# DLRM tower: embedding lookups, pairwise feature dot products and a three-layer MLP

A Trainium2 kernel in raw Bass, and a series of changes to it. Each change is traced through the code, then its result is given.

The kernel works through the batch in units of 256 samples. Gathered tables come in by indirect DMA and are transposed on the tensor engine. Held tables are split into f32r high and low parts and multiplied by one-hot matrices that the vector engine builds. Pairwise products of the features go through `ps_gram` and a DRAM scratch into `z`, and the MLP of unit `i - 1` runs interleaved with unit `i`, with the last two units finished after the loop. Each engine has its own program, and only semaphore counts order them, including where buffers share addresses, such as `held_raw` with `held_l` and the `late` buffers with `hot`.

## The inputs

The reference program's inputs, by name, type and shape:

~~~text
r_dense_x: float32 [2048, 128]
ids: int32 [2048, 26]
tbl_0: float32 [1250, 128]
tbl_1: float32 [1250, 128]
tbl_2: float32 [1000, 128]
tbl_3: float32 [1000, 128]
tbl_4: float32 [1000, 128]
tbl_5: float32 [1000, 128]
tbl_6: float32 [1250, 128]
tbl_7: float32 [125000, 128]
tbl_8: float32 [12500, 128]
tbl_9: float32 [1000, 128]
tbl_10: float32 [1250, 128]
tbl_11: float32 [12500, 128]
tbl_12: float32 [1000, 128]
tbl_13: float32 [1250, 128]
tbl_14: float32 [12500, 128]
tbl_15: float32 [1250, 128]
tbl_16: float32 [12500, 128]
tbl_17: float32 [1000, 128]
tbl_18: float32 [12500, 128]
tbl_19: float32 [12500, 128]
tbl_20: float32 [12500, 128]
tbl_21: float32 [1000, 128]
tbl_22: float32 [1250, 128]
tbl_23: float32 [1250, 128]
tbl_24: float32 [1000, 128]
tbl_25: float32 [1000, 128]
W_top1: float32 [479, 512]
b_top1: float32 [512]
W_top2: float32 [512, 256]
b_top2: float32 [256]
W_top3: float32 [256, 1]
~~~

## The kernel

This version passes the check below.

~~~python
import concourse.bass as bass
from concourse import mybir
from contextlib import ExitStack
import math
def diagonals(features):
    wide = features - 1
    half = wide // 2
    short = (half - 1) // 3
    split = 2 * short + 1
    first = [1, short + 1, split + 1]
    rest = [(half + 1, 0, half), (split, 0, half), (split, half, half)]
    return [[(n * wide, first[c] + n, 0, wide) for n in range(short)] + [(short * wide, *rest[c])] for c in range(3)]
def pairs(features):
    out = []
    for chunk in diagonals(features):
        for _, d, first, rows in chunk:
            for i in range(first, first + rows):
                a, b = i, i + d
                if b >= features:
                    a, b = i + 1, b - features
                out.append((min(a, b), max(a, b)))
    return out
def dlrm_tower_kernel(nc, x_t, ids_g, ids_h, gathered, held, w1, b1, w2, b2, w3, out):
    fp32 = mybir.dt.float32
    f32r = mybir.dt.float32r
    i32 = mybir.dt.int32
    u32 = mybir.dt.uint32
    ALU = mybir.AluOpType
    ACT = mybir.ActivationFunctionType
    UC = x_t.shape[1]
    UNITS, NH = ids_h.shape[0], ids_h.shape[1] // UC
    D = gathered[0].shape[1]
    B = UNITS * UC
    NG = len(gathered)
    F = NG + 1 + NH
    DENSE = NG
    TILE = 128
    UNIT = UC // TILE
    S = 4
    SIDES = 2
    PAIR = S // SIDES
    M = PAIR * F
    SIDE = 128 // SIDES
    FR = F + 1
    ROWS_UP = SIDE * (SIDES - 1) + M + 1
    BANK = 512
    GB = 8
    BATCHES = UC // S // GB
    HALF = BATCHES // UNIT
    GROUPS = UC // S
    PAIRS = F * (F - 1) // 2
    ZC = 3
    ZR = PAIRS // ZC
    CHUNKS = diagonals(F)
    H1, H2 = w1.shape[1], w2.shape[1]
    N1, N2 = H1 // 128, H2 // 128
    HR = held.shape[0]
    HC = held.shape[1] // (NH * D)
    PIECES = 2
    PC = HC // PIECES
    SLOTS = NH
    PER_ROW = 2
    AHEAD = 2
    BANKS = [(f, min(4, NG - f)) for f in range(0, NG, 4)]
    NB = len(BANKS)
    NP = -(-NH // 2)
    RING = 3
    GRING = 2
    assert UNIT == 2 and N1 == 4 and N2 == 2 and NH % 2 == 0
    assert ZC * ZR == PAIRS and HR == 128 and PC * PIECES == HC and NH % PER_ROW == 0 and GB * M <= BANK
    def merged(*spans):
        at = [(start + (end - start) * (n + 0.5) / len(steps), m, n, step)
              for m, (steps, start, end) in enumerate(spans) for n, step in enumerate(steps)]
        return [step for *_, step in sorted(at)]
    HELD_BACK = [("l1", n) for n in range(N1)] + [("l2", n) for n in range(N2)]
    def steps(later, last=False):
        rows = [("rows", w) for w in range(UNIT * NB)]
        tables = [("held", o) for o in range(NH)]
        gram = [("gram", b) for b in range(BATCHES)]
        z = [("z", c) for c in range(ZC)] if later else []
        l1 = [("l1", n) for n in range(N1)] if later and not last else []
        l2 = [("l2", n) for n in range(N2)] + [("weigh", 0)] if later and not last else []
        l3 = [("l3", 0)] if later and not last else []
        following = [("next hot", (o, q)) for o in range(2) for q in range(PIECES)]
        found = []
        for step in merged((rows[:NB], 0.05, 0.8), (tables, 0, 1), ([("dense", 0)], 0.6, 0.8), (z, 0.58, 0.64),
                           (l1, 0.74, 1)):
            found.append(step)
            if step[0] == "held" and step[1] + 2 < NH:
                found += [("hot", (step[1] + 2, q)) for q in range(PIECES)]
        found += merged((rows[NB:], 0, 1), (gram[:HALF], 0.1, 1), (l2, 0, 0.7), (following[:PIECES], 0, 1))
        return found + [("parts", 0)] + merged((gram[HALF:], 0, 1), (l3, 0, 0.1), (following[PIECES:], 0, 1))
    def is_last(j):
        return j == UNITS - 1
    order = steps(False)
    ring = [(kind, k if kind == "rows" else k // 2) for kind, k in order
            if kind == "rows" or (kind == "held" and k % 2 == 0)]
    NE = len(ring)
    place = {bank: e for e, bank in enumerate(ring)}
    copies = [("dense", 0) if kind == "dense" else (kind, k) if kind == "rows" else (kind, k // 2) for kind, k in order
              if kind in ("rows", "dense") or (kind == "held" and k % 2 == 1)]
    def by_vector(kind, k):
        return False
    act_nth = {c: n for n, c in enumerate(c for c in copies if not by_vector(*c))}
    dve_nth = {c: n for n, c in enumerate(c for c in copies if by_vector(*c))}
    NA, NV = len(act_nth), len(dve_nth)
    def products_by_vector(b):
        return False
    GV = sum(products_by_vector(b) for b in range(BATCHES))
    GA = BATCHES - GV
    ctx = ExitStack()
    with ctx:
        placed_at = {}
        def sb(name, shape, dt):
            placed_at[name] = -(-nc.sbuf_base // 32) * 32
            return ctx.enter_context(nc.sbuf_tensor(name, shape, dt))
        def sem(name):
            return ctx.enter_context(nc.semaphore(name))
        gram = sb("gram", [ROWS_UP, PAIR, F, GROUPS], fp32)
        z_h = sb("z_h", [ZR, ZC, UC], f32r)
        z_l = sb("z_l", [ZR, ZC, UC], f32r)
        h1_h = sb("h1_h", [128, N1, UC], f32r)
        h1_x = sb("h1_x", [128, 2, UC], fp32)
        h2 = nc.alloc_sbuf_tensor_at("h2", [128, N2, UC], fp32, offset=placed_at["z_h"])
        y = nc.alloc_sbuf_tensor_at("y", [1, UC], fp32, offset=placed_at["h1_x"])
        def raw_and_low(name, shape, raw_shape=None, raw_name=None):
            low = sb(name, shape, f32r)
            return nc.alloc_sbuf_tensor_at(raw_name or name[:-1] + "raw", raw_shape or shape, fp32,
                                           offset=placed_at[name]), low
        idx = sb("idx", [128, B // TILE, NG], i32)
        emb = sb("emb", [128, UNIT, NG, D], fp32)
        z_raw, h1_l = raw_and_low("h1_l", [128, N1, UC], [ZR, ZC, UC], "z_raw")
        dense = sb("dense", [128, UC], fp32)
        ident = sb("ident", [128, 128], fp32)
        row_ids = sb("row_ids", [HR, HC], i32)
        ids_row = sb("ids_row", [128, SLOTS, UC], i32)
        hot = sb("hot", [HR, 2, HC, UC], f32r)
        late = {}
        late_at = placed_at["hot"]
        for name, shape, dt in (("z_raw", [ZR, ZC, UC], fp32), ("z_h", [ZR, ZC, UC], f32r), ("z_l", [ZR, ZC, UC], f32r),
                                ("den_h", [128, S, GROUPS], f32r), ("den_l", [128, S, GROUPS], f32r),
                                ("weigh", [128, 2, UC], fp32), ("y", [1, UC], fp32)):
            late[name] = nc.alloc_sbuf_tensor_at("late_" + name, shape, dt, offset=late_at)
            late_at += 4 * math.prod(shape[1:])
        assert late_at <= placed_at["hot"] + 4 * 2 * HC * UC
        held_h = sb("held_h", [HR, NH, HC, D], f32r)
        held_raw, held_l = raw_and_low("held_l", [HR, NH, HC, D])
        feat = sb("feat", [128, UC, F], fp32)
        feat_v = feat[:, :, :].rearrange("d b f -> d f b")
        den_h = sb("den_h", [128, S, GROUPS], f32r)
        den_l = sb("den_l", [128, S, GROUPS], f32r)
        w1z_h = sb("w1z_h", [ZR, ZC, H1], f32r)
        w1z_raw, w1z_l = raw_and_low("w1z_l", [ZR, ZC, H1])
        w1d_h = sb("w1d_h", [128, H1], f32r)
        w1d_raw, w1d_l = raw_and_low("w1d_l", [128, H1])
        w2_h = sb("w2_h", [128, N1, H2], f32r)
        w2_raw, w2_l = raw_and_low("w2_l", [128, N1, H2])
        w3_sb = sb("w3_sb", [128, N2], fp32)
        ones = sb("ones", [128, 1], fp32)
        b1_sb = sb("b1_sb", [128, N1], fp32)
        b2_sb = sb("b2_sb", [128, N2], fp32)
        weight_parts = [tuple(w[:, c, :] for w in (w1z_raw, w1z_h, w1z_l)) for c in range(ZC)]
        weight_parts += [tuple(w[:] for w in (w1d_raw, w1d_h, w1d_l))]
        weight_parts += [tuple(w[:, c:c + 2, :] for w in (w2_raw, w2_h, w2_l)) for c in range(0, N1, 2)]
        NW = len(weight_parts)
        products_dram = nc.dram_tensor("products_dram", [2, S, FR, F, GROUPS], fp32)
        def ps(name, shape):
            return ctx.enter_context(nc.psum_tensor(name, shape, fp32))
        ps_feat = ps("ps_feat", [128, RING, BANK])
        ps_gram = ps("ps_gram", [128, GRING, BANK])
        ps_mix = ps("ps_mix", [128, 2, BANK])
        ps_rows = ps("ps_rows", [128, 1, BANK])
        row_nums = ps_rows[0:HR, 0, 0:HC].bitcast(i32)
        first_ids_in = sem("first_ids_in")
        other_ids_in = sem("other_ids_in")
        rows_in = [[sem(f"rows_in{h}_{w}") for w in range(NB)] for h in range(UNIT)]
        ids_row_in = [sem(f"ids_row_in{p}") for p in range(NH // PER_ROW)]
        dense_in = sem("dense_in")
        held_in = [sem(f"held_in{o}") for o in range(NH)]
        weights_in = sem("weights_in")
        small_in = sem("small_in")
        cleared = sem("cleared")
        numbered = sem("numbered")
        rows_numbered = sem("rows_numbered")
        held_high = sem("held_high")
        held_split = sem("held_split")
        w_high = sem("w_high")
        w_split = sem("w_split")
        hot_made = sem("hot_made")
        hot_used = sem("hot_used")
        rows_full = sem("rows_full")
        held_full = sem("held_full")
        act_out = sem("act_out")
        dve_out = sem("dve_out")
        gram_done = sem("gram_done")
        gram_act = sem("gram_act")
        gram_dve = sem("gram_dve")
        gram_stored = sem("gram_stored")
        dense_high = sem("dense_high")
        dense_low = sem("dense_low")
        z_in = [sem(f"z_in{c}") for c in range(ZC)]
        z_high = sem("z_high")
        z_low = sem("z_low")
        l1_done = sem("l1_done")
        h1_full = sem("h1_full")
        h1_high = sem("h1_high")
        h1_low = sem("h1_low")
        l2_done = sem("l2_done")
        h2_made = sem("h2_made")
        first_weighed = sem("first_weighed")
        weighed = sem("weighed")
        l3_done = sem("l3_done")
        y_made = sem("y_made")
        y_out = sem("y_out")
        block = ctx.enter_context(nc.Block())
        def reached(eng, s, value):
            if value > 0:
                eng.wait_ge(s, value)
        def copied_out(eng, i, *bank):
            if bank in dve_nth:
                reached(eng, dve_out, i * NV + dve_nth[bank] + 1)
            else:
                reached(eng, act_out, i * NA + act_nth[bank] + 1)
        last_bank = {("l1", 0): (ps_feat, 0), ("l1", 1): (ps_feat, 1), ("l1", 2): (ps_feat, 2), ("l1", 3): (ps_gram, 0),
                     ("l2", 0): (ps_gram, 1), ("l2", 1): (ps_mix, 1), ("l3", 0): (ps_rows, 0)}
        mix = {("l1", 0): 0, ("l1", 1): 1, ("l1", 2): 0, ("l1", 3): 1, ("l2", 0): 0, ("l2", 1): 1, ("l3", 0): 0}
        def bank_of(j, kind, k):
            bank, slot = last_bank[kind, k] if is_last(j) else (ps_mix, mix[kind, k])
            return bank[:, slot, 0:UC]
        def products_out(eng, nth):
            if nth < 0:
                return
            i, b = nth // BATCHES, nth % BATCHES
            if products_by_vector(b):
                reached(eng, gram_dve, i * GV + sum(products_by_vector(c) for c in range(b + 1)))
            else:
                reached(eng, gram_act, i * GA + sum(not products_by_vector(c) for c in range(b + 1)))
        def products_copy(i, b):
            src = ps_gram[0:ROWS_UP, (i * BATCHES + b) % GRING, 0:GB * M].rearrange("p (g c) -> p c g", g=GB)
            return gram[:, :, :, b * GB:(b + 1) * GB].rearrange("p s j g -> p (s j) g"), src
        def slot_of(i, bank):
            return (i * NE + place[bank]) % RING
        def feature_bank(i, kind, k):
            if kind == "rows":
                h, (first, n) = k // NB, BANKS[k % NB]
                src = ps_feat[:, slot_of(i, (kind, k)), 0:n * TILE].rearrange("d (f b) -> d f b", f=n)
                return src, slice(first, first + n), slice(h * TILE, (h + 1) * TILE)
            if kind == "held":
                src = ps_feat[:, slot_of(i, (kind, k)), 0:2 * UC].rearrange("d (f b) -> d f b", f=2)
                return src, slice(DENSE + 1 + 2 * k, DENSE + 3 + 2 * k), slice(0, UC)
            return dense[:].unsqueeze(1), slice(DENSE, DENSE + 1), slice(0, UC)
        def z_of(j):
            return (late["z_raw"], late["z_h"], late["z_l"]) if is_last(j) else (z_raw, z_h, z_l)
        def dense_of(j):
            return (late["den_h"], late["den_l"]) if is_last(j) else (den_h, den_l)
        def weigh_of(j):
            return late["weigh"] if j == UNITS - 2 else h1_x
        def y_of(j):
            return late["y"] if j == UNITS - 2 else y
        def dense_cols():
            return dense[:].rearrange("d (g s) -> d s g", s=S)
        def load_table(eng, o):
            eng.dma_start(held_raw[:, o, :, :], held[:, o * HC * D:(o + 1) * HC * D].rearrange("p (c d) -> p c d", c=HC)
                          ).then_inc(held_in[o], 16)
        def store_products(eng, i, which):
            for s in which:
                side, within = divmod(s, PAIR)
                row = side * SIDE + within * F
                eng.dma_start(products_dram[i % 2, s, :, :, :], gram[row:row + FR, within, :, :]).then_inc(gram_stored, 16)
        def load_pairs(eng, i, which):
            for c, chunk in enumerate(CHUNKS):
                for p, d, row, rows in chunk[which]:
                    at = (i % 2) * S * FR * F * GROUPS + (row * (F + 1) + d) * GROUPS
                    eng.dma_start(z_of(i)[0][p:p + rows, c, :],
                                  bass.AP(products_dram, at, [[(F + 1) * GROUPS, rows], [FR * F * GROUPS, S], [1, GROUPS]])
                                  ).then_inc(z_in[c], 16)
        @block.sync
        def _(sp):
            def weights():
                for c in range(ZC):
                    sp.dma_start(w1z_raw[:, c, :], w1[c * ZR:(c + 1) * ZR, :]).then_inc(weights_in, 16)
                sp.dma_start(w1d_raw[:], w1[PAIRS:PAIRS + D, :]).then_inc(weights_in, 16)
                sp.dma_start(w2_raw[:], w2.rearrange("(c p) n -> p c n", p=128)).then_inc(weights_in, 16)
                sp.dma_start(w3_sb[:], w3[:, :]).then_inc(small_in, 16)
                sp.dma_start(b1_sb[:], b1[:, :]).then_inc(small_in, 16)
                sp.dma_start(b2_sb[:], b2[:, :]).then_inc(small_in, 16)
            def load_dense(i):
                reached(sp, dense_low, i)
                sp.dma_start(dense[:], x_t[i * D:(i + 1) * D, :]).then_inc(dense_in, 16)
            def load_ids_rows(i, p):
                reached(sp, hot_made, ((i - 1) * NH + (p + 1) * PER_ROW) * PIECES)
                sp.dma_start(ids_row[:, p * PER_ROW:(p + 1) * PER_ROW, :].rearrange("q o b -> q (o b)"),
                             ids_h[i:i + 1, p * PER_ROW * UC:(p + 1) * PER_ROW * UC].to_broadcast([128, PER_ROW * UC])
                             ).then_inc(ids_row_in[p], 16)
            def products_through_dram(i):
                sp.wait_ge(gram_act, (i + 1) * GA)
                reached(sp, gram_dve, (i + 1) * GV)
                store_products(sp, i, range(S // 2) if is_last(i) else range(S))
                sp.wait_ge(gram_stored, (i + 1) * S * 16)
                if is_last(i):
                    sp.wait_ge(hot_used, UNITS * NH)
                else:
                    reached(sp, l2_done, i * N2)
                load_pairs(sp, i, slice(0, 3) if is_last(i) else slice(None))
            def store_y(j):
                sp.wait_ge(y_made, j + 1)
                sp.dma_start(out[:, j * UC:(j + 1) * UC], y_of(j)[:]).then_inc(y_out, 16)
            sp.dma_start(idx[:, 0:UNIT, :], ids_g[:, 0:UNIT, :]).then_inc(first_ids_in, 16)
            load_ids_rows(0, 0)
            sp.wait_ge(held_in[0], 16)
            for o in range(AHEAD, NH):
                if o % PER_ROW == 0:
                    load_ids_rows(0, o // PER_ROW)
                load_table(sp, o)
                if o == AHEAD:
                    sp.dma_start(idx[:, UNIT:, :], ids_g[:, UNIT:, :]).then_inc(other_ids_in, 16)
            load_dense(0)
            for i in range(UNITS):
                if i == 0:
                    weights()
                if not is_last(i):
                    for p in range(NH // PER_ROW):
                        load_ids_rows(i + 1, p)
                    load_dense(i + 1)
                if i > 0 and not is_last(i):
                    store_y(i - 1)
                products_through_dram(i)
            store_y(UNITS - 2)
            store_y(UNITS - 1)
            sp.wait_ge(y_out, 16 * UNITS)
        @block.gpsimd
        def _(pool):
            nc.gpsimd.iota(row_ids[:], pattern=[[1, HC]], base=0, channel_multiplier=HC).then_inc(numbered, 1)
            pool.wait_ge(cleared, 1)
            nc.gpsimd.affine_select(out=ident[:], in_=ident[:], compare_op=ALU.not_equal, fill=1.0, base=0,
                                    pattern=[[-1, 128]], channel_multiplier=1).then_inc(numbered, 1)
            def gather(i):
                for h in range(UNIT):
                    for w, (first, count) in enumerate(BANKS):
                        reached(pool, rows_full, (i - 1) * UNIT * NB + h * NB + w + 1)
                        for f in range(first, first + count):
                            table = gathered[f]
                            pool.indirect_dma_start(
                                emb[:, h, f, :], None, table,
                                bass.IndirectOffsetOnAxis(
                                    ap=idx[:, i * UNIT + h, f:f + 1].bitcast(u32), axis=0),
                            ).then_inc(rows_in[h][w], 16)
            pool.wait_ge(first_ids_in, 16)
            gather(0)
            pool.wait_ge(other_ids_in, 16)
            for i in range(1, UNITS):
                gather(i)
        @block.tensor
        def _(pe):
            def bank_free(i, bank):
                nth = i * NE + place[bank] - RING
                if nth >= 0:
                    copied_out(pe, nth // NE, *ring[nth % NE])
            def rows(i, k):
                h, w = k // NB, k % NB
                first, count = BANKS[w]
                bank_free(i, ("rows", k))
                pe.wait_ge(rows_in[h][w], 16 * count * (i + 1))
                for f in range(count):
                    ins = nc.tensor.transpose(ps_feat[:, slot_of(i, ("rows", k)), f * TILE:(f + 1) * TILE],
                                              emb[:, h, first + f, :], ident[:])
                ins.then_inc(rows_full, 1)
            def table(i, o):
                n = i * NH + o
                if o % 2 == 0:
                    bank_free(i, ("held", o // 2))
                if i == 0:
                    pe.wait_ge(held_split, o + 1)
                dst = ps_feat[:, slot_of(i, ("held", o // 2)), (o % 2) * UC:(o % 2 + 1) * UC]
                for c in range(HC):
                    if c % PC == 0:
                        pe.wait_ge(hot_made, n * PIECES + c // PC + 1)
                    nc.tensor.matmul(dst, held_h[:, o, c, :], hot[:, n % 2, c, :], start=c == 0, stop=False)
                    ins = nc.tensor.matmul(dst, held_l[:, o, c, :], hot[:, n % 2, c, :], start=False, stop=c == HC - 1)
                ins.then_inc(hot_used, 1)
            def products(i, b):
                if b % HALF == 0:
                    h = b // HALF
                    tile = [c for c in copies if c[0] != "rows" or c[1] // NB <= h]
                    for out_of, count, nths in ((act_out, NA, act_nth), (dve_out, NV, dve_nth)):
                        mine = [nths[c] for c in tile if c in nths]
                        if mine:
                            pe.wait_ge(out_of, i * count + max(mine) + 1)
                nth = i * BATCHES + b
                products_out(pe, nth - GRING)
                for g in range(GB):
                    for side in range(SIDES):
                        b0 = (b * GB + g) * S + side * PAIR
                        two = feat[:, b0:b0 + PAIR, :].rearrange("d s f -> d (s f)")
                        ins = nc.tensor.matmul(ps_gram[side * SIDE:side * SIDE + M, nth % GRING, g * M:(g + 1) * M],
                                               two, two, start=True, stop=True)
                ins.then_inc(gram_done, 1)
            def three(w_high, w_low, v_high, v_low):
                return [(w_high, v_high), (w_high, v_low), (w_low, v_high)]
            def l2_terms(k, c):
                n = slice(k * 128, (k + 1) * 128)
                return three(w2_h[:, c, n], w2_l[:, c, n], h1_h[:, c, :], h1_l[:, c, :])
            def l1_chunk(j, k, c):
                n = slice(k * 128, (k + 1) * 128)
                if c == 0:
                    terms = three(w1d_h[:, n], w1d_l[:, n], *(part[:, :, :] for part in dense_of(j)))
                else:
                    terms = three(w1z_h[:, c - 1, n], w1z_l[:, c - 1, n], *(part[:, c - 1, :] for part in z_of(j)[1:]))
                for m, term in enumerate(terms):
                    ins = nc.tensor.matmul(bank_of(j, "l1", k), *term, start=c == 0 and m == 0,
                                           stop=c == ZC and m == 2)
                if c == ZC:
                    ins.then_inc(l1_done, 1)
            def mix_free(j, kind, k):
                if kind == "l1" and k == 0:
                    reached(pe, y_made, j)
                elif kind == "l1" and k == 1:
                    reached(pe, h2_made, j * N2)
                elif kind == "l1":
                    pe.wait_ge(h1_high, j * N1 + k - 1)
                elif kind == "l2":
                    pe.wait_ge(h1_high, j * N1 + 3 + k)
                else:
                    pe.wait_ge(h2_made, j * N2 + 1)
            def later(j, kind, k):
                if not is_last(j):
                    mix_free(j, kind, k)
                if kind == "l1":
                    if k == 0:
                        pe.wait_ge(dense_low, j + 1)
                        pe.wait_ge(w_split, NW)
                    for c in range(ZC + 1):
                        if k == 0 and c > 0:
                            pe.wait_ge(z_low, j * ZC + c)
                        l1_chunk(j, k, c)
                elif kind == "l2":
                    for c in range(N1 - 1):
                        if k == 0:
                            pe.wait_ge(h1_low, j * N1 + c + 1)
                        for m, term in enumerate(l2_terms(k, c)):
                            nc.tensor.matmul(bank_of(j, "l2", k), *term, start=c == 0 and m == 0, stop=False)
                    if k == N2 - 1:
                        pe.wait_ge(h1_low, (j + 1) * N1)
                        for other in range(N2):
                            for m, term in enumerate(l2_terms(other, N1 - 1)):
                                ins = nc.tensor.matmul(bank_of(j, "l2", other), *term, start=False, stop=m == 2)
                            ins.then_inc(l2_done, 1)
                elif kind == "l3" and is_last(j):
                    o = bank_of(j, kind, k)
                    for c in range(N2):
                        pe.wait_ge(h2_made, j * N2 + c + 1)
                        ins = nc.tensor.matmul(o[0:1, :], w3_sb[:, c:c + 1], h2[:, c, :], start=c == 0, stop=c == N2 - 1)
                    ins.then_inc(l3_done, 1)
                elif kind == "l3":
                    pe.wait_ge(weighed, j + 1)
                    nc.tensor.matmul(bank_of(j, kind, k)[0:1, :], ones[:], weigh_of(j)[:, 1, :], start=True, stop=True
                                     ).then_inc(l3_done, 1)
            def unit(i):
                for kind, k in steps(i > 0, is_last(i)):
                    if kind == "rows":
                        rows(i, k)
                    elif kind == "held":
                        table(i, k)
                    elif kind == "gram":
                        products(i, k)
                    elif kind in ("l1", "l2", "l3"):
                        later(i - 1, kind, k)
            pe.wait_ge(numbered, 2)
            pe.wait_ge(cleared, 3)
            unit(0)
            pe.wait_ge(small_in, 48)
            for i in range(1, UNITS):
                unit(i)
            j = UNITS - 1
            for kind, k in HELD_BACK:
                later(j - 1, kind, k)
            products_out(pe, (j + 1) * BATCHES - 1)
            products_out(pe, (j + 1) * BATCHES - 2)
            pe.wait_ge(dense_low, j + 1)
            for n in range(N1):
                l1_chunk(j, n, 0)
            for c in range(ZC):
                pe.wait_ge(z_low, j * ZC + c + 1)
                for n in range(N1):
                    l1_chunk(j, n, c + 1)
            later(j - 1, "l3", 0)
            pe.wait_ge(h2_made, j * N2)
            for n in range(N2):
                later(j, "l2", n)
            later(j, "l3", 0)
        @block.scalar
        def _(act):
            def table_high(o):
                act.wait_ge(held_in[o], 16)
                nc.scalar.copy(held_h[:, o, :, :], held_raw[:, o, :, :]).then_inc(held_high, 1)
            def weights_high(n):
                if n == 0:
                    act.wait_ge(weights_in, 16 * (ZC + 2))
                raw, high, _ = weight_parts[n]
                nc.scalar.copy(high, raw).then_inc(w_high, 1)
            def features(i, kind, k):
                if (kind, k) not in act_nth:
                    return
                if kind == "dense":
                    act.wait_ge(dense_in, 16 * (i + 1))
                    reached(act, gram_done, i * BATCHES)
                elif kind == "rows":
                    act.wait_ge(rows_full, i * UNIT * NB + k + 1)
                else:
                    act.wait_ge(hot_used, i * NH + 2 * k + 2)
                src, f, b = feature_bank(i, kind, k)
                nc.scalar.copy(feat_v[:, f, b], src).then_inc(act_out, 1)
            def dense_part(i):
                if is_last(i):
                    act.wait_ge(hot_used, UNITS * NH)
                else:
                    reached(act, l1_done, i * N1)
                nc.scalar.copy(dense_of(i)[0][:], dense_cols()).then_inc(dense_high, 1)
            def products(i, b):
                if products_by_vector(b):
                    return
                if b < 2:
                    reached(act, gram_stored, i * S * 16)
                act.wait_ge(gram_done, i * BATCHES + b + 1)
                nc.scalar.copy(*products_copy(i, b)).then_inc(gram_act, 1)
            def later(j, kind, k):
                if kind == "z":
                    act.wait_ge(z_in[k], 16 * len(CHUNKS[k]) * (j + 1))
                    if not is_last(j):
                        reached(act, l1_done, j * N1)
                        reached(act, weighed, j)
                    raw, high, _ = z_of(j)
                    nc.scalar.copy(high[:, k, :], raw[:, k, :]).then_inc(z_high, 1)
                elif kind == "l1":
                    act.wait_ge(h1_full, j * N1 + k + 1)
                    nc.scalar.activation(h1_h[:, k, :], bank_of(j, kind, k), ACT.Relu, bias=b1_sb[:, k:k + 1]
                                         ).then_inc(h1_high, 1)
                elif kind == "l2" and k == N2 - 1:
                    for n in range(N2):
                        act.wait_ge(l2_done, j * N2 + n + 1)
                        nc.scalar.activation(h2[:, n, :], bank_of(j, "l2", n), ACT.Relu,
                                             bias=b2_sb[:, n:n + 1]).then_inc(h2_made, 1)
            def unit(i):
                for kind, k in steps(i > 0, is_last(i)):
                    if kind in ("rows", "dense"):
                        features(i, kind, k)
                    elif kind == "held" and k % 2 == 1:
                        features(i, kind, k // 2)
                    elif kind == "gram":
                        products(i, k)
                        if i == 0 and k == 0:
                            for n in range(NW):
                                weights_high(n)
                    elif kind == "parts":
                        dense_part(i)
                    elif kind in ("z", "l1", "l2"):
                        later(i - 1, kind, k)
                    elif kind == "hot" and k[1] == 0 and i == 0 and k[0] + 1 < NH:
                        table_high(k[0] + 1)
            for o in range(AHEAD):
                load_table(act, o)
            act.wait_ge(cleared, 2)
            nc.scalar.copy(h1_x[:, 1, 0:1], ones[:])
            for o in range(3):
                table_high(o)
            unit(0)
            act.wait_ge(small_in, 48)
            for i in range(1, UNITS):
                unit(i)
            act.wait_ge(gram_act, UNITS * GA)
            reached(act, gram_dve, UNITS * GV)
            store_products(act, UNITS - 1, range(S // 2, S))
            for kind, k in HELD_BACK:
                if kind == "l1":
                    later(UNITS - 2, kind, k)
            act.wait_ge(gram_stored, UNITS * S * 16)
            load_pairs(act, UNITS - 1, slice(3, None))
            later(UNITS - 2, "l2", N2 - 1)
            for c in range(ZC):
                later(UNITS - 1, "z", c)
            for n in range(N1):
                later(UNITS - 1, "l1", n)
            later(UNITS - 1, "l2", N2 - 1)
        @block.vector
        def _(dve):
            nc.vector.memset(ident[:], 0.0).then_inc(cleared, 1)
            nc.vector.memset(ones[:], 1.0).then_inc(cleared, 1)
            nc.vector.memset(ps_gram[:], 0.0).then_inc(cleared, 1)
            def table_low(o):
                dve.wait_ge(held_high, o + 1)
                nc.vector.tensor_tensor(held_l[:, o, :, :], held_raw[:, o, :, :], held_h[:, o, :, :].bitcast(fp32),
                                        ALU.subtract).then_inc(held_split, 1)
            def weights_low(n):
                dve.wait_ge(w_high, n + 1)
                raw, high, low = weight_parts[n]
                nc.vector.tensor_tensor(low, raw, high.bitcast(fp32), ALU.subtract).then_inc(w_split, 1)
            def one_hot(i, o, q):
                n = i * NH + o
                if q == 0:
                    dve.wait_ge(ids_row_in[o // PER_ROW], 16 * (i + 1))
                    reached(dve, hot_used, n - 1)
                chunks = slice(q * PC, (q + 1) * PC)
                nc.vector.tensor_tensor(hot[:, n % 2, chunks, :],
                                        bass.AP(ids_row, (n % SLOTS) * UC, [[SLOTS * UC, HR], [0, PC], [1, UC]]),
                                        row_nums[:, chunks].unsqueeze(2).to_broadcast([HR, PC, UC]),
                                        ALU.is_equal).then_inc(hot_made, 1)
            def features(i, kind, k):
                if (kind, k) not in dve_nth:
                    return
                dve.wait_ge(rows_full, i * UNIT * NB + k + 1)
                src, f, b = feature_bank(i, kind, k)
                nc.vector.tensor_copy(feat_v[:, f, b], src).then_inc(dve_out, 1)
            def dense_part(i):
                dve.wait_ge(dense_high, i + 1)
                high, low = dense_of(i)
                nc.vector.tensor_tensor(low[:], dense_cols(), high[:].bitcast(fp32), ALU.subtract
                                        ).then_inc(dense_low, 1)
            def products(i, b):
                if not products_by_vector(b):
                    return
                if b < 2:
                    reached(dve, gram_stored, i * S * 16)
                dve.wait_ge(gram_done, i * BATCHES + b + 1)
                nc.vector.tensor_copy(*products_copy(i, b)).then_inc(gram_dve, 1)
            def weigh(j):
                dve.wait_ge(h2_made, (j + 1) * N2)
                to = weigh_of(j)
                nc.vector.tensor_scalar(to[:, 0, :], h2[:, 0, :], w3_sb[:, 0:1], None, ALU.mult
                                        ).then_inc(first_weighed, 1)
                dve.wait_ge(first_weighed, j + 1)
                nc.vector.scalar_tensor_tensor(to[:, 1, :], h2[:, 1, :], w3_sb[:, 1:2], to[:, 0, :],
                                               ALU.mult, ALU.add).then_inc(weighed, 1)
            def h1_lower(j, k):
                dve.wait_ge(h1_high, j * N1 + k + 1)
                dve.wait_ge(h1_full, j * N1 + k + 1)
                nc.vector.tensor_tensor(h1_l[:, k, :], h1_x[:, k % 2, :], h1_h[:, k, :].bitcast(fp32),
                                        ALU.subtract).then_inc(h1_low, 1)
            def later(j, kind, k):
                if kind == "z":
                    dve.wait_ge(z_high, j * ZC + k + 1)
                    raw, high, low = z_of(j)
                    nc.vector.tensor_tensor(low[:, k, :], raw[:, k, :], high[:, k, :].bitcast(fp32),
                                            ALU.subtract).then_inc(z_low, 1)
                elif kind == "l1":
                    dve.wait_ge(l1_done, j * N1 + k + 1)
                    if k == 0:
                        reached(dve, y_out, 16 * min(j, UNITS - 2))
                    if k >= 2:
                        dve.wait_ge(h1_low, j * N1 + k - 1)
                    nc.vector.tensor_scalar(h1_x[:, k % 2, :], bank_of(j, kind, k), b1_sb[:, k:k + 1], 0.0, ALU.add, ALU.max
                                            ).then_inc(h1_full, 1)
                    if k >= 1:
                        h1_lower(j, k - 1)
                    if k == N1 - 1:
                        h1_lower(j, k)
                elif kind == "weigh":
                    dve.wait_ge(h1_low, (j + 1) * N1)
                    weigh(j)
                elif kind == "l3":
                    dve.wait_ge(l3_done, j + 1)
                    nc.vector.tensor_copy(y_of(j)[:].rearrange("o (g s) -> o s g", s=S),
                                          bank_of(j, kind, k)[0:1, :].rearrange("o (s g) -> o s g", s=S)).then_inc(y_made, 1)
            def unit(i):
                for kind, k in steps(i > 0, is_last(i)):
                    if kind == "hot":
                        if i == 0 and k[1] == 0:
                            table_low(k[0])
                        one_hot(i, *k)
                        if i == 1 and k[1] == PIECES - 1 and k[0] - 2 < NW:
                            weights_low(k[0] - 2)
                    elif kind == "next hot":
                        if not is_last(i):
                            one_hot(i + 1, *k)
                    elif kind in ("rows", "dense"):
                        features(i, kind, k)
                    elif kind == "parts":
                        dense_part(i)
                    elif kind == "gram":
                        products(i, k)
                    elif kind in ("z", "l1", "weigh", "l3"):
                        later(i - 1, kind, k)
            dve.wait_ge(numbered, 1)
            nc.vector.tensor_copy(row_nums, row_ids[:]).then_inc(rows_numbered, 1)
            dve.wait_ge(rows_numbered, 1)
            for o in range(2):
                for q in range(PIECES):
                    one_hot(0, o, q)
                table_low(o)
            unit(0)
            dve.wait_ge(small_in, 48)
            for i in range(1, UNITS):
                unit(i)
            for kind, k in HELD_BACK:
                if kind == "l1":
                    later(UNITS - 2, kind, k)
            for c in range(ZC):
                later(UNITS - 1, "z", c)
            later(UNITS - 2, "weigh", 0)
            for n in range(N1):
                later(UNITS - 1, "l1", n)
            later(UNITS - 2, "l3", 0)
            later(UNITS - 1, "l3", 0)
SAMPLES = 256
HELD = 10
def kernel(**inputs):
    import numpy as _np
    import concourse.bacc as _bacc
    from concourse import mybir as _mybir
    from concourse.bass_utils import run_bass_kernel_spmd as _run
    lay = {name: _np.asarray(a) for name, a in inputs.items()}
    nt = lay["ids"].shape[1]
    fewest = min(lay[f"tbl_{t}"].shape[0] for t in range(nt))
    held = [t for t in range(nt) if lay[f"tbl_{t}"].shape[0] == fewest][:HELD]
    gathered = [t for t in range(nt) if t not in held]
    place = gathered + [nt] + held
    row = {}
    for a in range(nt + 1):
        for b in range(a + 1, nt + 1):
            row[a, b] = len(row)
    order = [row[tuple(sorted((place[a], place[b])))] for a, b in pairs(nt + 1)]
    order += list(range(len(row), lay["W_top1"].shape[0]))
    assert sorted(order) == list(range(lay["W_top1"].shape[0]))
    lay["W_top1"] = lay["W_top1"][order]
    lay["ids_h"] = lay["ids"][:, held].reshape(-1, SAMPLES, HELD).transpose(0, 2, 1).reshape(-1, HELD * SAMPLES)
    short = -fewest % 128
    lay["held"] = _np.concatenate([_np.pad(lay.pop(f"tbl_{t}"), ((0, short), (0, 0))).reshape(128, -1) for t in held], 1)
    lay["ids"] = lay["ids"][:, gathered].reshape(-1, 128, len(gathered)).transpose(1, 0, 2)
    dim = lay["r_dense_x"].shape[1]
    lay["dense_t"] = lay.pop("r_dense_x").reshape(-1, SAMPLES, dim).transpose(0, 2, 1).reshape(-1, SAMPLES)
    for name in ("b_top1", "b_top2", "W_top3"):
        lay[name] = lay[name].reshape(-1, 128).T
    nc = _bacc.Bacc("TRN2", target_bir_lowering=False, num_devices=1)
    arrays, ap = {}, {}
    for name, a in lay.items():
        a = _np.ascontiguousarray(a)
        arrays[f"in_{name}"] = a
        ap[name] = nc.dram_tensor(f"in_{name}", a.shape, _mybir.dt.from_np(a.dtype), kind="ExternalInput").ap()
    rows = lay["ids_h"].shape[0] * SAMPLES
    out = nc.dram_tensor("out_y", (1, rows), _mybir.dt.float32, kind="ExternalOutput").ap()
    dlrm_tower_kernel(nc, ap["dense_t"], ap["ids"], ap["ids_h"], [ap[f"tbl_{t}"] for t in gathered],
                      ap["held"], ap["W_top1"], ap["b_top1"], ap["W_top2"],
                      ap["b_top2"], ap["W_top3"], out)
    r = _run(nc, [arrays], core_ids=[0])
    return r.results[0]["out_y"].reshape(rows, 1)
~~~

## The check

Each version is built for the chip and then run in the instruction-level simulator with its race detector on. The run must end, and the outputs must be finite and agree with the reference within bounds. A version can fail by a data race (a PSUM bank conflict among them), a semaphore race, a deadlock, NaN or inf, wrong values, a read of memory that it has not written, or a refusal by the build. The simulator fills memory that was never written with NaN and refuses most reads of bytes that still belong to an earlier tile.

## Change 1, to the kernel above

~~~diff
--- before.py
+++ after.py
@@ -61,6 +61,7 @@
     SLOTS = NH
     PER_ROW = 2
     AHEAD = 2
+    DIRECT = 2
     BANKS = [(f, min(4, NG - f)) for f in range(0, NG, 4)]
     NB = len(BANKS)
     NP = -(-NH // 2)
@@ -170,6 +171,7 @@
         ps_gram = ps("ps_gram", [128, GRING, BANK])
         ps_mix = ps("ps_mix", [128, 2, BANK])
         ps_rows = ps("ps_rows", [128, 1, BANK])
+        ps_raw = [banks[0:HR, :, :].rearrange("p n d -> p (n d)") for banks in (ps_mix, ps_gram)]
         row_nums = ps_rows[0:HR, 0, 0:HC].bitcast(i32)
         first_ids_in = sem("first_ids_in")
         other_ids_in = sem("other_ids_in")
@@ -184,6 +186,7 @@
         rows_numbered = sem("rows_numbered")
         held_high = sem("held_high")
         held_split = sem("held_split")
+        raw_copied = sem("raw_copied")
         w_high = sem("w_high")
         w_split = sem("w_split")
         hot_made = sem("hot_made")
@@ -380,6 +383,8 @@
                 ins.then_inc(hot_used, 1)
             def products(i, b):
                 if b % HALF == 0:
+                    if i == 0:
+                        pe.wait_ge(held_split, NH)
                     h = b // HALF
                     tile = [c for c in copies if c[0] != "rows" or c[1] // NB <= h]
                     for out_of, count, nths in ((act_out, NA, act_nth), (dve_out, NV, dve_nth)):
@@ -490,6 +495,11 @@
             later(j, "l3", 0)
         @block.scalar
         def _(act):
+            def table_raw(o):
+                if o - 2 >= DIRECT:
+                    act.wait_ge(held_split, o - 1)
+                act.wait_ge(held_in[o], 16)
+                nc.scalar.copy(ps_raw[o % 2], held_raw[:, o, :, :].rearrange("p c d -> p (c d)")).then_inc(raw_copied, 1)
             def table_high(o):
                 act.wait_ge(held_in[o], 16)
                 nc.scalar.copy(held_h[:, o, :, :], held_raw[:, o, :, :]).then_inc(held_high, 1)
@@ -557,12 +567,15 @@
                         later(i - 1, kind, k)
                     elif kind == "hot" and k[1] == 0 and i == 0 and k[0] + 1 < NH:
                         table_high(k[0] + 1)
+                        table_raw(k[0] + 1)
             for o in range(AHEAD):
                 load_table(act, o)
-            act.wait_ge(cleared, 2)
+            act.wait_ge(cleared, 3)
             nc.scalar.copy(h1_x[:, 1, 0:1], ones[:])
             for o in range(3):
                 table_high(o)
+                if o >= DIRECT:
+                    table_raw(o)
             unit(0)
             act.wait_ge(small_in, 48)
             for i in range(1, UNITS):
@@ -588,8 +601,14 @@
             nc.vector.memset(ps_gram[:], 0.0).then_inc(cleared, 1)
             def table_low(o):
                 dve.wait_ge(held_high, o + 1)
-                nc.vector.tensor_tensor(held_l[:, o, :, :], held_raw[:, o, :, :], held_h[:, o, :, :].bitcast(fp32),
-                                        ALU.subtract).then_inc(held_split, 1)
+                if o < DIRECT:
+                    nc.vector.tensor_tensor(held_l[:, o, :, :], held_raw[:, o, :, :], held_h[:, o, :, :].bitcast(fp32),
+                                            ALU.subtract).then_inc(held_split, 1)
+                else:
+                    dve.wait_ge(raw_copied, o - DIRECT + 1)
+                    nc.vector.tensor_tensor(held_l[:, o, :, :].rearrange("p c d -> p (c d)"), ps_raw[o % 2],
+                                            held_h[:, o, :, :].rearrange("p c d -> p (c d)").bitcast(fp32),
+                                            ALU.subtract).then_inc(held_split, 1)
             def weights_low(n):
                 dve.wait_ge(w_high, n + 1)
                 raw, high, low = weight_parts[n]
~~~

The change stages raw tables from `DIRECT` on in `ps_mix` and `ps_gram` for `table_low` to read, and raises scalar's opening wait on `cleared` to 3. Two things are to be checked: whether each `table_raw` write follows the memset and the last `table_low` read of the same banks, and whether tensor's first write into those banks follows `table_low`'s last read.

`table_raw(o)` runs for o = 2 to 9, even tables into `ps_mix` and odd ones into `ps_gram`. The memset of `ps_gram` is the third increment of `cleared`, and `act.wait_ge(cleared, 3)` stands before every copy. `ps_mix` has no earlier user. Tables 2 and 3 are the first copies into their banks. From table 4 on, the copy waits for `held_split` of o - 1, the count that `table_low(o - 2)`, the previous reader of those banks, gives. In return `table_low(o)` waits for `raw_copied` of o - 1, given by `table_raw(o)` itself, so `held_raw` has been read before `held_l` overwrites it.

Until `products(0, 0)`, tensor writes only `ps_feat`. There it waits for `held_split` of NH = 10, the count of `table_low(9)`, and `ps_gram` is written after that. The staged tables replace the memset's zeros in the rows of `ps_gram` that the matmuls do not write; `products_copy` carries those rows into `gram`, but they hold finite values and `load_pairs` takes no element from them. `ps_mix` is first written by `later(0, ...)` in `unit(1)`, further on in the same program. The wait closes no circle: `table_raw(9)` and `table_low(9)` sit behind `held` steps 6 and 7, before any `gram` step, and wait on no `gram_done`.

Verdict: it passes the check.

Result: the version passed the check.

## Change 2, on top of change 1

~~~diff
--- before.py
+++ after.py
@@ -574,8 +574,6 @@
             nc.scalar.copy(h1_x[:, 1, 0:1], ones[:])
             for o in range(3):
                 table_high(o)
-                if o >= DIRECT:
-                    table_raw(o)
             unit(0)
             act.wait_ge(small_in, 48)
             for i in range(1, UNITS):
@@ -601,14 +599,8 @@
             nc.vector.memset(ps_gram[:], 0.0).then_inc(cleared, 1)
             def table_low(o):
                 dve.wait_ge(held_high, o + 1)
-                if o < DIRECT:
-                    nc.vector.tensor_tensor(held_l[:, o, :, :], held_raw[:, o, :, :], held_h[:, o, :, :].bitcast(fp32),
-                                            ALU.subtract).then_inc(held_split, 1)
-                else:
-                    dve.wait_ge(raw_copied, o - DIRECT + 1)
-                    nc.vector.tensor_tensor(held_l[:, o, :, :].rearrange("p c d -> p (c d)"), ps_raw[o % 2],
-                                            held_h[:, o, :, :].rearrange("p c d -> p (c d)").bitcast(fp32),
-                                            ALU.subtract).then_inc(held_split, 1)
+                nc.vector.tensor_tensor(held_l[:, o, :, :], held_raw[:, o, :, :], held_h[:, o, :, :].bitcast(fp32),
+                                        ALU.subtract).then_inc(held_split, 1)
             def weights_low(n):
                 dve.wait_ge(w_high, n + 1)
                 raw, high, low = weight_parts[n]
~~~

The change drops the `table_raw` call before `unit(0)` and makes `table_low` subtract from `held_raw` for every table, without waiting on `raw_copied`. Two things are to be checked: whether each remaining `table_raw` has finished reading `held_raw` before `table_low` writes `held_l` at the same addresses, and whether those copies into `ps_raw` finish before tensor writes the same banks.

`held_raw` and `held_l` share one address, table by table. At `("hot", (2, 0))` scalar issues `table_high(3)` and then `table_raw(3)`, which reads `held_raw[:, 3]`. With o - 2 = 1 below `DIRECT`, that copy takes no wait on `held_split`. Vector's `table_low(3)` waits for `held_high` of 4. The fourth count comes from `table_high(3)`, the instruction in front of the copy, and `raw_copied` is no longer waited on. As soon as `table_high(3)` completes, vector may write `held_l[:, 3]` over the bytes that `table_raw(3)` is still reading. No wait orders that read before the write, so the two race.

Tensor's `products(0, 0)` waits for `act_out` up to the copy of `("held", 4)`. Scalar issues that copy at `held` step 9, after `table_raw(9)` at `("hot", (8, 0))`, and the Trainium skill (PSUM — Partial Sum Buffer) states that ScalarE's queue is strict FIFO. All staging copies therefore precede tensor's writes to `ps_gram` and, in `unit(1)`, to `ps_mix`. The second place holds; the race on `held_l` decides.

Verdict: it fails with a data race.

Result: the version failed with a data race.

~~~text
RaceCondition: Single-core race (core 0)
WRITE(held_l) without proper synchronization with prior op READ(held_raw_59) which is Activation instruction #8, but this WRITE is only synchronized with Activation instructions through #7.
Prior Instruction I-4902 : ACT TensorCopy wait:S[held_in3]>=16 out=[dt.float32@ps_gram_set:[[1024, 128], [1, 1024]]] in=[dt.float32@held_raw_59_set+3072:[[10240, 128], [1, 1024]]]  update:S[raw_copied]++1
Current Instruction I-5544 : DVE TensorTensor wait:S[held_high]>=4 out=[dt.float32r@held_l_set+3072:[[10240, 128], [1, 1024]]] in=[dt.float32@held_raw_59_set+3072:[[10240, 128], [1, 1024]], dt.float32@held_h_set+3072:[[10240, 128], [1, 1024]]] op=AluOpType.subtract  update:S[held_split]++1
~~~

## Change 3, on top of change 1

~~~diff
--- before.py
+++ after.py
@@ -583,12 +583,8 @@
             act.wait_ge(gram_act, UNITS * GA)
             reached(act, gram_dve, UNITS * GV)
             store_products(act, UNITS - 1, range(S // 2, S))
-            for kind, k in HELD_BACK:
-                if kind == "l1":
-                    later(UNITS - 2, kind, k)
             act.wait_ge(gram_stored, UNITS * S * 16)
             load_pairs(act, UNITS - 1, slice(3, None))
-            later(UNITS - 2, "l2", N2 - 1)
             for c in range(ZC):
                 later(UNITS - 1, "z", c)
             for n in range(N1):
@@ -601,14 +597,8 @@
             nc.vector.memset(ps_gram[:], 0.0).then_inc(cleared, 1)
             def table_low(o):
                 dve.wait_ge(held_high, o + 1)
-                if o < DIRECT:
-                    nc.vector.tensor_tensor(held_l[:, o, :, :], held_raw[:, o, :, :], held_h[:, o, :, :].bitcast(fp32),
-                                            ALU.subtract).then_inc(held_split, 1)
-                else:
-                    dve.wait_ge(raw_copied, o - DIRECT + 1)
-                    nc.vector.tensor_tensor(held_l[:, o, :, :].rearrange("p c d -> p (c d)"), ps_raw[o % 2],
-                                            held_h[:, o, :, :].rearrange("p c d -> p (c d)").bitcast(fp32),
-                                            ALU.subtract).then_inc(held_split, 1)
+                nc.vector.tensor_tensor(held_l[:, o, :, :], held_raw[:, o, :, :], held_h[:, o, :, :].bitcast(fp32),
+                                        ALU.subtract).then_inc(held_split, 1)
             def weights_low(n):
                 dve.wait_ge(w_high, n + 1)
                 raw, high, low = weight_parts[n]
@@ -631,8 +621,7 @@
                 nc.vector.tensor_copy(feat_v[:, f, b], src).then_inc(dve_out, 1)
             def dense_part(i):
                 dve.wait_ge(dense_high, i + 1)
-                high, low = dense_of(i)
-                nc.vector.tensor_tensor(low[:], dense_cols(), high[:].bitcast(fp32), ALU.subtract
+                nc.vector.tensor_tensor(den_l[:], dense_cols(), den_h[:].bitcast(fp32), ALU.subtract
                                         ).then_inc(dense_low, 1)
             def products(i, b):
                 if not products_by_vector(b):
@@ -643,11 +632,10 @@
                 nc.vector.tensor_copy(*products_copy(i, b)).then_inc(gram_dve, 1)
             def weigh(j):
                 dve.wait_ge(h2_made, (j + 1) * N2)
-                to = weigh_of(j)
-                nc.vector.tensor_scalar(to[:, 0, :], h2[:, 0, :], w3_sb[:, 0:1], None, ALU.mult
+                nc.vector.tensor_scalar(h1_x[:, 0, :], h2[:, 0, :], w3_sb[:, 0:1], None, ALU.mult
                                         ).then_inc(first_weighed, 1)
                 dve.wait_ge(first_weighed, j + 1)
-                nc.vector.scalar_tensor_tensor(to[:, 1, :], h2[:, 1, :], w3_sb[:, 1:2], to[:, 0, :],
+                nc.vector.scalar_tensor_tensor(h1_x[:, 1, :], h2[:, 1, :], w3_sb[:, 1:2], h1_x[:, 0, :],
                                                ALU.mult, ALU.add).then_inc(weighed, 1)
             def h1_lower(j, k):
                 dve.wait_ge(h1_high, j * N1 + k + 1)
~~~

The change removes scalar's held-back steps for unit `UNITS - 2`, makes `table_low` read `held_raw` for every table, and fixes vector's `dense_part` and `weigh` to `den_h`, `den_l` and `h1_x`. Two things are to be checked: whether `h1_high` and `h2_made` reach every count waited for, and whether `table_raw` finishes reading `held_raw` before `table_low` writes the overlapping `held_l`.

Scalar raises `h1_high` by N1 = 4 and `h2_made` by N2 = 2 per unit. Without its held-back steps they stop at 4(UNITS - 2) and 2(UNITS - 2). Vector's `h1_lower(UNITS - 2, 0)` needs one more `h1_high`, while scalar's next `l1` step needs `h1_full` of 4(UNITS - 1) + 1 from that blocked vector: a deadlock. Vector's `dense_part(UNITS - 1)` also overwrites `den_l`, which tensor's held-back `l1` still reads. Both lie in or after `unit(UNITS - 1)`.

Before `unit(0)` scalar issues `table_high(0)`, `table_high(1)`, `table_high(2)` and then `table_raw(2)`, which reads `held_raw[:, 2]`. Its guard o - 2 >= `DIRECT` is false, so it takes no `held_split` wait. Vector's `table_low(2)`, at the first `hot` step of `unit(0)`, waits for `held_high` of 3 only. `table_high(2)` gives that count, one instruction ahead of the copy, and `raw_copied` is not consulted. Vector then writes `held_l[:, 2]` into the bytes that `table_raw(2)` is reading. This race belongs to the first table staged, so it is met long before the faults at the end.

Verdict: it fails with a data race.

Result: the version failed with a data race.

~~~text
RaceCondition: Single-core race (core 0)
WRITE(held_l) without proper synchronization with prior op READ(held_raw_59) which is Activation instruction #7, but this WRITE is only synchronized with Activation instructions through #6.
Prior Instruction I-4900 : ACT TensorCopy wait:S[held_in2]>=16 out=[dt.float32@ps_mix_set:[[1024, 128], [1, 1024]]] in=[dt.float32@held_raw_59_set+2048:[[10240, 128], [1, 1024]]]  update:S[raw_copied]++1
Current Instruction I-5528 : DVE TensorTensor wait:S[held_high]>=3 out=[dt.float32r@held_l_set+2048:[[10240, 128], [1, 1024]]] in=[dt.float32@held_raw_59_set+2048:[[10240, 128], [1, 1024]], dt.float32@held_h_set+2048:[[10240, 128], [1, 1024]]] op=AluOpType.subtract  update:S[held_split]++1
~~~
